# A change to a kernel

A Trainium2 kernel in raw Bass for eight cores. Each change is traced through the code before it is run; then its result is given, and at the end why.

## The inputs

From the reference program:

~~~python
kernel_name = 'mk_flamingo_gated_d1_seqx_r8_2c33f2'
~~~

The reference program's inputs, by name, type and shape, before any split over the cores:

~~~text
x: float32 [128, 64, 128]
ctx_1024: float32 [128, 64, 128]
mask_BxS2_ff1: float32 [128, 64]
g_xattn: float32 [1]
g_ffn: float32 [1]
L0_xattn_wq: float32 [128, 128]
L0_xattn_bq: float32 [128]
L0_xattn_wk: float32 [128, 128]
L0_xattn_bk: float32 [128]
L0_xattn_wv: float32 [128, 128]
L0_xattn_bv: float32 [128]
L0_ffn_gate_w: float32 [16, 128]
L0_ffn_expert_bias: float32 [16]
L0_ffn_w1: float32 [16, 128, 128]
L0_ffn_w2: float32 [16, 128, 128]
L0_ffn_w3: float32 [16, 128, 128]
L0_ffn_sw1: float32 [128, 128]
L0_ffn_sw2: float32 [128, 128]
L0_ffn_sw3: float32 [128, 128]
~~~

## The kernel

This version passes the check below. Parts that the changes do not touch are left out, as marked.

~~~python
from contextlib import ExitStack
import numpy as np
import concourse.bass as bass
from concourse import mybir
F32 = mybir.dt.float32
F32R = mybir.dt.float32r
F16 = mybir.dt.float16
U32 = mybir.dt.uint32
ALU = mybir.AluOpType
ACT = mybir.ActivationFunctionType
AX_X = mybir.AxisListType.X
CORES = 8
BATCH_ALL, SEQ, DIM = 128, 64, 128
HEADS, DH = 16, 8
EXPERTS, TOP_K = 16, 4
BATCH = BATCH_ALL // CORES
TOKENS = BATCH * SEQ
TILES = TOKENS // 128
QT = 256
QB, QTILES = QT // SEQ, QT // 128
QUARTERS = TOKENS // QT
PROJ = ((0, 1), (1, 2), (2, 4))
CHUNKS = ((0, 2), (2, 4))
GROUPS, GH = 4, 4
PAIRS = HEADS // 2
TERMS = 3
SROWS = TERMS * 32 + 2
KROWS = SROWS + 2
VCOLS = 2 * DH + 1
STEPS = EXPERTS + 1
RING = 4
GATE_GROUPS = ((0, 1), (1, 3), (3, 7), (7, 11), (11, EXPERTS))
WARM = 7
SHIFT = 16.0
SHIFT_PAIR = float(np.full(2, SHIFT, np.float16).view(np.float32)[0])
SCALE = float(1.0 / np.sqrt(DH))
EPS = 1e-5
NEVER = 1e30
PIECES = ((0, 3), (3, 8), (8, 13), (13, STEPS))
PACK_A = {"wk3": GROUPS * 96, "bk3": GROUPS, "ident": 128}
PACK_B = {"wq3": GROUPS * 96, "wv": DIM, "bq3": GROUPS, "head": GH, "tanh_in": 2, "bv": DIM, "ebias": EXPERTS,
          "ids": EXPERTS, "gateT": EXPERTS, "wq": DIM, "wk": DIM, "bq": 1, "bk": 1}
def attend(q, fill):
    def ahead(step, quarter, *batches):
        if quarter >= QUARTERS:
            return []
        return [(step, quarter * QB + b) for b in batches] if batches else [(step, quarter)]
# ... lines 48 to 66 left out
def schedule():
    s = [("ln1_stats", 0), ("ln1_scale", 0), ("k_fast", 0), ("xT", 0), ("ln1_stats", 1), ("q_fast", 0), ("diag", 0)]
    s += [("q_slow", 1), ("k_slow", 1), ("q_rest", 1), ("k_rest", 1), ("q_stack", 1), ("k_stack", 1), ("scores", 0)]
    s += [("scores", 1), ("w_high", 0), ("w_rest", 0), ("max", 0), ("max", 1), ("scores", 2), ("scores", 3)]
    s += [("w_high", 1), ("w_rest", 1), ("w_high", 2), ("w_rest", 2), ("k_slow", 2), ("max", 2), ("max", 3)]
    s += [("neg", 0), ("maxT", 0), ("ln1_scale", 1), ("k_rest", 2), ("small", 0), ("v", 0), ("v_sum", 0), ("xT", 1)]
    s += [("q_slow", 2), ("v_split", 0), ("diag", 1), ("q_rest", 2)]
    s += attend(0, {0: [("scores", 4), ("scores", 5), ("max", 4), ("max", 5)],
                    3: [("q_stack", 2), ("k_stack", 2), ("v", 1), ("v_sum", 1)], 5: [("v_split", 1)], 6: [("w2_load", 0)]})
    s += attend(1, {2: [("v", 2)], 3: [("v_sum", 2), ("w2_high", 0), ("v_split", 2), ("ln2_stats", 0), ("w2_high", 1),
                                       ("w2_high", 2)]})
    s += attend(2, {1: [("ln2_stats", 1), ("w2_rest", 0), ("w2_rest", 1), ("w2_rest", 2)],
                    2: [("ln2_scale", 0), ("ln2_scale", 1)],
                    3: [("x2T", 0), ("x2T", 1), ("x2_rest", 0), ("x2_rest", 1)]})
    s += attend(3, {0: [("logits", 0)] + [("router", 0, part) for part in range(6)], 1: [("pv", 10), ("pv", 11)],
                    2: [("w_high", 3), ("gexp", 0), ("silu_table", 0), ("up", 0, 0), ("router", 0, 6), ("router", 0, 7)],
                    3: [("norm", 5), ("up", 0, 1), ("gateT", 0)], 5: [("up", 1, 0)]})
    table = {(0, 0): [("w_rest", 3)], (0, 1): [("w2_high", 3), ("norm", TILES - 1), ("ln2_stats", 2)],
             (0, 2): [("ln2_scale", 2), ("ln2_stats", 3)], (0, 3): [("ln2_scale", 3), ("w2_rest", 3)],
             (0, 4): [("x2T", 2)], (0, 5): [("x2_rest", 2), ("x2T", 3)], (0, 6): [("x2_rest", 3)],
             (0, 8): [("logits", 1), ("router", 1, 0), ("router", 1, 1)], (0, 9): [("router", 1, 2), ("router", 1, 3)],
             (0, 10): [("router", 1, 4)], (0, 11): [("router", 1, 5)],
             (0, 12): [("gexp", 1), ("router", 1, 6), ("router", 1, 7)], (0, 15): [("gateT", 1)],
             (1, 4): [("y", 0)], (1, 6): [("out", 0)]}
    for c in range(len(CHUNKS)):
        for step in range(STEPS):
            s += table.get((c, step), []) + [("ffn", c, step)]
    return s + [("downs", 1), ("y", 1), ("out", 1)]
def after(eng, sem, count):
    if count > 0:
        eng.wait_ge(sem, count)
def build(nc, x, ctxT, mask, pack_a, pack_b, w1T, w2T, w3T, out):
    with ExitStack() as ctx:
        def sb(name, shape, dt=F32):
            return ctx.enter_context(nc.sbuf_tensor(name, shape, dt))
        def sem(name):
            return ctx.enter_context(nc.semaphore(name))
        def sems(name, n):
            return [sem(f"{name}{i}") for i in range(n)]
        x_t = x.rearrange("b s d -> (b s) d").rearrange("(t p) d -> p t d", p=128)
        out_t = out.rearrange("b s d -> (b s) d").rearrange("(t p) d -> p t d", p=128)
        mask_scr = nc.dram_tensor("mask_scr", [2, TOKENS], F16, kind="Internal").ap()
        q_scr, k_scr = (nc.dram_tensor(n, [128, 2, TOKENS], F16, kind="Internal").ap() for n in ("q_scr", "k_scr"))
        gate_scr = nc.dram_tensor("gate_scr", [EXPERTS, TOKENS], F32, kind="Internal").ap()
# ... lines 111 to 125 left out
        bearer = sb("bearer", [128, 1])
        w1_h, w1_l, w3_h, w3_l = (sb(n, [128, STEPS, 128], F32R) for n in ("w1_h", "w1_l", "w3_h", "w3_l"))
        w2_h, w2_l = (sb(n, [128, STEPS, 128], F32R) for n in ("w2_h", "w2_l"))
        x_s, xn, x1 = (sb(n, [128, TILES, DIM]) for n in ("x_s", "xn", "x1"))
# ... lines 130 to 134 left out
        LATE = TOKENS - QT * PROJ[0][1]
# ... lines 136 to 142 left out
        neg_max = sb("neg_max", [128, QUARTERS, 2, QB * GROUPS * 2], F16)
        maxT_s = sb("maxT_s", [2 * QB * GROUPS * 2, QUARTERS, 128], F16)
        probs, probs_h, probs_l = (sb(n, [128, RING, 512], dt)
                                   for n, dt in (("probs", F32), ("probs_h", F16), ("probs_l", F16)))
        prob, prob_h, prob_l = ([m[:, i, :] for i in range(RING)] for m in (probs, probs_h, probs_l))
        inv_sum = sb("inv_sum", [128, TILES, PAIRS, 2])
        x2_h, x2_l = sb("x2_h", [128, TOKENS], F32R), sb("x2_l", [128, TOKENS], F32R)
        lg, biased, chosen, masked, shifted, gexp, gate = (
            sb(n, [128, TILES, EXPERTS]) for n in ("lg", "biased", "chosen", "masked", "shifted", "gexp", "gate"))
        top8, top8_at = sb("top8", [128, TILES, 8]), sb("top8_at", [128, TILES, 8], U32)
        top_at = sb("top_at", [128, TILES, 8])
        hit = sb("hit", [128, TOP_K, TILES, EXPERTS])
        top, gsum, ginv = (sb(n, [128, TILES]) for n in ("top", "gsum", "ginv"))
        gateTr = xnT[0:EXPERTS, :]
        CH = QT * max(b - a for a, b in CHUNKS)
        gated_hid = prob[2:4]
        silu, hid = ([m[:, 2 * i:2 * i + 2, :].rearrange("p r n -> p (r n)").bitcast(F32) for i in range(2)]
                          for m in (probs_l, probs_h))
        u_h, u_l = ([sb(f"{n}{i}", [128, CH], F32R) for i in range(3)] for n in ("u_h", "u_l"))
        gate_b = sb("gate_b", [128, EXPERTS, CH])
        STAGED = 3 * STEPS * 128
        staged = gate_b.rearrange("p e t -> p (e t)")[:, EXPERTS * CH - STAGED:]
        w1_in, w3_in, w2_in = (staged[:, i * STEPS * 128:(i + 1) * STEPS * 128].rearrange("p (e i) -> p e i", i=128)
                               for i in range(3))
        yT = v_s.rearrange("p t d -> p (t d)")[:, 0:CH]
        bank = [ctx.enter_context(nc.psum_tensor(f"bank{i}", [128, 512], F32)) for i in range(8)]
        H1, H3, Y, O, W, M = (0, 1), (2, 4), (3, 5), 4, (5, 6), 7
        K_BANKS = (0, 1, 2, 3)
        Q_BANKS = (4, 5, 6, 0)
        KEY_BANKS = (None, 7, 4)
        V_BANKS = (3, 2, 2)
        X2_BANKS = (2, 7, 5, 6)
        OUT_BANKS = (6, 7)
        def out_bank(t):
            return Y[0] if t % 2 else O
        d_pack_a, d_pack_b, d_mask, d_mask_scr, d_mask_k = (
            sem(n) for n in ("d_pack_a", "d_pack_b", "d_mask", "d_mask_scr", "d_mask_k"))
        d_x, d_ctx, d_out = sems("d_x", len(CHUNKS)), sems("d_ctx", len(PROJ)), sem("d_out")
        d_w1, d_w3, d_w2 = sems("d_w1_", len(PIECES)), sems("d_w3_", len(PIECES)), sem("d_w2")
        d_q_scr, d_q, d_k_scr, d_k = sem("d_q_scr"), sem("d_q"), sem("d_k_scr"), sem("d_k")
        d_max, d_scr = sems("d_max", QUARTERS), sem("d_scr")
        d_gate = sems("d_gate", len(GATE_GROUPS))
        c_tanh, c_mask, c_id16, c_gate, c_bv = (
            sem(f"c_{n}") for n in ("tanh", "mask", "id16", "gate", "bv"))
        z_stack, z_v, z_ones = sem("z_stack"), sem("z_v"), sem("z_ones")
        w_hi, w_lo, w2_hi, w2_lo = (sem(n) for n in ("w_hi", "w_lo", "w2_hi", "w2_lo"))
        ln_stats, ln_mv, ln_ve, ln_rs, ln_neg, ln_shift, ln1_xn, ln2_x2 = (
            sem(f"ln_{n}") for n in ("stats", "mv", "ve", "rs", "neg", "shift", "xn", "x2"))
        z_half, z_warm = sem("z_half"), sem("z_warm")
        xT_t, xT_c = sem("xT_t"), sem("xT_c")
        k3_mm, k3_hi, k3_lo, q3_mm, q3_hi, q3_lo = (
            sem(n) for n in ("k3_mm", "k3_hi", "k3_lo", "q3_mm", "q3_hi", "q3_lo"))
        q_mm, q_hi, q_lo, k_mm, k_hi, k_lo = (sem(n) for n in ("q_mm", "q_hi", "q_lo", "k_mm", "k_hi", "k_lo"))
        v_mm, v_sum, v_hi, v_lo = (sem(n) for n in ("v_mm", "v_sum", "v_hi", "v_lo"))
        q_diagd, s_mm, s_max, s_neg, s_negl, m_t, m_c = (
            sem(f"a_{n}") for n in ("q_diagd", "s_mm", "s_max", "s_neg", "s_negl", "m_t", "m_c"))
        st_mm, p_exp, p_lo, pv_mm, o_inv, o_norm, x1_add = (
            sem(f"a_{n}") for n in ("st_mm", "p_exp", "p_lo", "pv_mm", "o_inv", "o_norm", "x1_add"))
        x2_t, x2_hi, x2_lo, lg_mm, r_chain, r_exp, g_done, g_t, g_c = (
            sem(f"r_{n}") for n in ("x2_t", "x2_hi", "x2_lo", "lg_mm", "chain", "exp", "done", "g_t", "g_c"))
        h1_mm, h3_mm, f_silu, f_hid, f_gated, f_uh, f_ul, w2_mm = (
            sem(f"f_{n}") for n in ("h1_mm", "h3_mm", "silu", "hid", "gated", "uh", "ul", "w2_mm"))
        y_c, y_t, y_out = sem("t_y_c"), sem("t_y_t"), sem("t_y_out")
        STACK = TERMS * 16
        LAST = STEPS * len(CHUNKS) - 1
        ROUTER, ROUTER_EXP = 13, 11
        def tiles(part):
            return range(part[0] * QTILES, part[1] * QTILES)
        def tile_slice(part):
            return slice(part[0] * QTILES, part[1] * QTILES)
        def cols(part):
            return slice(part[0] * QT, part[1] * QT)
        def width(part):
            return QT * (part[1] - part[0])
        def late(part):
            return slice(cols(part).start - width(PROJ[0]), cols(part).stop - width(PROJ[0]))
        def proj_of(q):
            return next(i for i, (a, b) in enumerate(PROJ) if a <= q < b)
        def chunk_of(q):
            return next(i for i, (a, b) in enumerate(CHUNKS) if a <= q < b)
        def expert(f):
            c, s = divmod(f, STEPS)
            return s - 1 if c == 0 else (s + 1) % STEPS - 1
        def gated_ready(eng, f):
            if expert(f) < 0:
                eng.wait_ge(f_hid, f + 1)
            else:
                eng.wait_ge(f_gated, gated(f + 1))
        def probs_done(eng, f):
            if f < 2:
                eng.wait_ge(pv_mm, 2 * TILES - RING + 2 * f + 2)
                eng.wait_ge(p_lo, 2 * TILES - 1 + f)
        def gated(f):
            return sum(expert(i) >= 0 for i in range(f))
        def v_view(m, t, b):
            return m[64 * b:64 * b + 64, t, :, b * VCOLS:b * VCOLS + 2 * DH]
        def v_rows(t, b):
            return v_s[64 * b:64 * b + 64, t, :].rearrange("p t (a d) -> p t a d", a=PAIRS)
        def half_tiles(c, half):
            a = CHUNKS[c][0] * QTILES + half * QTILES
            return slice(a, a + QTILES)
        def diag_slot(q):
            return slice(q % 2 * QB, q % 2 * QB + QB)
        def stack_batches(q):
            return q_stack[0:SROWS, :, q * QT:(q + 1) * QT].rearrange("r g (b n) -> r b g n", n=SEQ)
        def spread_maxima(eng, q):
            eng.wait_ge(m_c, q + 1)
            eng.dma_start(
                q_diag[SROWS:KROWS, diag_slot(q), :, :, :].rearrange("h b g (a j) s -> h (b g a) (j s)", j=2),
                maxT_s[:, q, :]).then_inc(d_max[q], 16)
        block = ctx.enter_context(nc.Block())
        @block.sync
        def _(sp):
            def load_x(i):
                sp.dma_start(x_s[:, tile_slice(CHUNKS[i]), :], x_t[:, tile_slice(CHUNKS[i]), :]).then_inc(d_x[i], 16)
            def load_ctx(i):
                sp.dma_start(ctx_s[:, cols(PROJ[i])], ctxT[:, cols(PROJ[i])]).then_inc(d_ctx[i], 16)
            def load_weights(n):
                a, b = PIECES[n]
                for w_in, w, landed in ((w1_in, w1T, d_w1[n]), (w3_in, w3T, d_w3[n])):
                    sp.dma_start(w_in[:, a:b, :], w.rearrange("p (e i) -> p e i", i=128)[:, a:b, :]).then_inc(landed, 16)
# ... lines 264 to 280 left out
            for step, n, *more in schedule():
                if step in ("q_rest", "k_rest"):
                    done, through, both, scr = (
                        (q_lo, d_q_scr, q_hl, q_scr) if step == "q_rest" else (k_lo, d_k_scr, k_hl, k_scr))
                    sp.wait_ge(done, n)
                    sp.dma_start(scr[:, :, cols(PROJ[n])], both[:, :, late(PROJ[n])]).then_inc(through, 16)
                if step in ("q_stack", "k_stack"):
# ... lines 288 to 300 left out
                if step == "gateT":
# ... lines 302 to 305 left out
                    for experts, landed in zip(GATE_GROUPS, d_gate):
# ... lines 307 to 311 left out
                        if n > 0:
                            sp.wait_ge(f_gated, EXPERTS * (n - 1) + group.stop)
                        sp.dma_start(gate_b[:, group, :], gate_scr[group, at].partition_broadcast(128)).then_inc(landed, 16)
                if step == "out":
                    for half in range(2):
# ... lines 317 to 321 left out
        def _(pe):
            frees = {}
            def take(i, semaphore, count):
                if i in frees:
                    pe.wait_ge(*frees[i])
                frees[i] = (semaphore, count)
                return bank[i]
            def down(f):
                c, s = divmod(f, STEPS)
                w = expert(f) + 1
                if s == 0:
                    take(Y[c], y_c, 2 * c + 2)
                if c == 0 and w in [a for a, _ in PIECES]:
                    pe.wait_ge(w2_lo, [a for a, _ in PIECES].index(w) + 1)
                pe.wait_ge(f_uh, f + 1)
                pe.matmul(bank[Y[c]][:, 0:CH], w2_h[:, w, :], u_h[f % 3][:, :], start=(s == 0), stop=False)
                pe.matmul(bank[Y[c]][:, 0:CH], w2_l[:, w, :], u_h[f % 3][:, :], start=False, stop=False)
                pe.wait_ge(f_ul, f + 1)
                pe.matmul(bank[Y[c]][:, 0:CH], w2_h[:, w, :], u_l[f % 3][:, :], start=False,
                          stop=(s == STEPS - 1)).then_inc(w2_mm, 1)
            taken = []
            def up(f, which):
                c, w = f // STEPS, expert(f) + 1
                at = cols(CHUNKS[c])
                if which == 0:
                    pe.wait_ge(x2_lo, CHUNKS[c][1])
                    if c == 0 and w in [a for a, _ in PIECES]:
                        pe.wait_ge(w_lo, 2 * [a for a, _ in PIECES].index(w) + 2)
                    dst, hi, lo, done = take(H1[f % 2], f_silu, f + 1), w1_h, w1_l, h1_mm
                else:
                    dst, hi, lo, done = take(H3[f % 2], f_hid, f + 1), w3_h, w3_l, h3_mm
                pe.matmul(dst[:, :], hi[:, w, :], x2_h[:, at], start=True, stop=False)
                pe.matmul(dst[:, :], lo[:, w, :], x2_h[:, at], start=False, stop=False)
                pe.matmul(dst[:, :], hi[:, w, :], x2_l[:, at], start=False, stop=True).then_inc(done, 1)
            pe.wait_ge(z_v, 1)
            for _ in range(WARM):
                pe.matmul(bank[M][:, :], v_l[:, 0, 0:4, :].rearrange("p a c -> p (a c)")[:, 0:128],
                          v_l.rearrange("p t a c -> p (t a c)")[:, 0:512], start=True, stop=True)
            for step, n, *more in schedule():
                if step == "k_fast":
                    pe.wait_ge(d_pack_a, 16)
                    pe.wait_ge(d_ctx[0], 16)
                    for g in range(GROUPS):
                        pe.matmul(take(K_BANKS[g], k3_lo, g + 1)[0:96, 0:width(PROJ[0])], wk3[:, 96 * g:96 * g + 96],
                                  ctx_s[:, cols(PROJ[0])], start=True, stop=True).then_inc(k3_mm, 1)
                if step == "q_fast":
                    pe.wait_ge(d_pack_b, 16)
                    pe.wait_ge(xT_c, 1)
                    for g in range(GROUPS):
                        pe.matmul(take(Q_BANKS[g], q3_lo, g + 1)[0:96, 0:width(PROJ[0])], wq3[:, 96 * g:96 * g + 96],
                                  xnT[:, cols(PROJ[0])], start=True, stop=True).then_inc(q3_mm, 1)
                if step == "xT":
                    pe.wait_ge(d_pack_a, 16)
                    pe.wait_ge(ln1_xn, n + 1)
                    dst = take(M, xT_c, n + 1)
                    for i, t in enumerate(tiles(CHUNKS[n])):
                        last = pe.transpose(dst[:, i * 128:(i + 1) * 128], xn[:, t, :], ident)
                    last.then_inc(xT_t, 1)
                if step == "q_slow":
                    pe.wait_ge(xT_c, chunk_of(PROJ[n][0]) + 1)
                    pe.matmul(take(H3[0], q_lo, n)[:, 0:width(PROJ[n])], wq, xnT[:, cols(PROJ[n])],
                              start=True, stop=True).then_inc(q_mm, 1)
                if step == "k_slow":
                    pe.wait_ge(d_ctx[n], 16)
                    pe.matmul(take(KEY_BANKS[n], k_lo, n)[:, 0:width(PROJ[n])], wk, ctx_s[:, cols(PROJ[n])],
                              start=True, stop=True).then_inc(k_mm, 1)
                if step == "v":
                    dst = take(V_BANKS[n], v_sum, n + 1)
                    for i, t in enumerate(tiles(PROJ[n])):
                        last = pe.matmul(dst[:, i * 128:(i + 1) * 128], ctx_s[:, t * 128:(t + 1) * 128], wv,
# ... lines 392 to 458 left out
                if step == "gateT":
                    pe.wait_ge(g_done, n + 1)
                    dst = take(M, g_c, n + 1)
                    for i, t in enumerate(tiles(CHUNKS[n])):
                        last = pe.transpose(dst[0:EXPERTS, i * 128:(i + 1) * 128], gate[:, t, :], ident)
                    last.then_inc(g_t, 1)
                if step == "ffn":
                    s, = more
                    f = STEPS * n + s
                    if (f, 0) not in taken:
                        up(f, 0)
                    if f >= 3 and f < LAST:
                        down(f - 3)
                    if (f, 1) not in taken:
# ... lines 473 to 479 left out
                if step == "out":
                    for half, i in enumerate(OUT_BANKS):
                        pe.wait_ge(y_c, 2 * n + half + 1)
                        dst = take(i, y_out, 2 * n + half + 1)
                        for j in range(QTILES):
                            t = half * QTILES + j
                            last = pe.transpose(dst[:, j * 128:(j + 1) * 128], yT[:, t * 128:(t + 1) * 128], ident)
                        last.then_inc(y_t, 1)
        @block.scalar
        def _(act):
            act.dma_start(pack_a_s[:, :], pack_a).then_inc(d_pack_a, 16)
            act.dma_start(pack_b_s[:, :], pack_b).then_inc(d_pack_b, 16)
            act.wait_ge(z_warm, 1)
            act.activation(warm[:, 1:2], warm[:, 0:1], ACT.Tanh)
            def round_u(f):
                gated_ready(act, f)
                after(act, w2_mm, f - 2)
                act.activation(u_h[f % 3][:, :], gated_hid[f % 2][:, :], ACT.Copy).then_inc(f_uh, 1)
            for step, n, *more in schedule():
                if step == "k_fast":
                    act.wait_ge(d_pack_a, 16)
                    for g in range(GROUPS):
                        act.wait_ge(k3_mm, g + 1)
                        act.activation(k_stack[0:96, g, cols(PROJ[0])], bank[K_BANKS[g]][0:96, 0:width(PROJ[0])],
                                       ACT.Identity, bias=bk3[0:96, g:g + 1]).then_inc(k3_hi, 1)
                if step == "xT":
                    act.wait_ge(xT_t, n + 1)
                    act.activation(xnT[:, cols(CHUNKS[n])], bank[M][:, :], ACT.Copy).then_inc(xT_c, 1)
                if step == "v_split":
                    part = PROJ[n]
                    act.wait_ge(z_v, 2)
                    act.wait_ge(v_sum, n + 1)
                    for b in range(2):
                        last = act.activation(v_view(v_h, tile_slice(part), b), v_rows(tile_slice(part), b), ACT.Copy)
                    last.then_inc(v_hi, 1)
                if step == "q_fast":
                    act.wait_ge(d_pack_b, 16)
                    for g in range(GROUPS):
                        act.wait_ge(q3_mm, g + 1)
                        act.activation(q_stack[0:96, g, cols(PROJ[0])], bank[Q_BANKS[g]][0:96, 0:width(PROJ[0])],
                                       ACT.Identity, bias=bq3[0:96, g:g + 1]).then_inc(q3_hi, 1)
                    act.activation(tanh_s[:, :], tanh_in, ACT.Tanh).then_inc(c_tanh, 1)
                if step == "w_high":
                    at = slice(*PIECES[n])
                    for w_in, hi, landed in ((w1_in, w1_h, d_w1[n]), (w3_in, w3_h, d_w3[n])):
                        act.wait_ge(landed, 16)
                        act.activation(hi[:, at, :], w_in[:, at, :], ACT.Copy).then_inc(w_hi, 1)
                if step == "w2_high":
                    at = slice(*PIECES[n])
                    act.wait_ge(d_w2, 16)
                    act.activation(w2_h[:, at, :], w2_in[:, at, :], ACT.Copy).then_inc(w2_hi, 1)
                if step in ("q_slow", "k_slow"):
                    mm, i, hi, bias, done = (
                        (q_mm, H3[0], q_h, bq, q_hi) if step == "q_slow" else (k_mm, KEY_BANKS[n], k_h, bk, k_hi))
                    act.wait_ge(mm, n)
                    act.activation(hi[:, late(PROJ[n])], bank[i][:, 0:width(PROJ[n])], ACT.Identity,
                                   bias=bias).then_inc(done, 1)
                if step == "maxT":
                    act.wait_ge(m_t, n + 1)
                    act.activation(maxT_s[:, n, :], bank[M][0:64, 0:64].bitcast(F16), ACT.Copy).then_inc(m_c, 1)
                    if n <= 1:
                        spread_maxima(act, n)
                if step == "st":
                    act.wait_ge(st_mm, n + 1)
                    after(act, p_lo, n + 1 - RING)
                    act.activation(prob[n % RING][:, :], bank[H1[n % 2]][:, :], ACT.Exp, scale=SCALE)
                    after(act, pv_mm, n + 1 - RING)
                    act.activation(prob_h[n % RING][:, :], bank[H1[n % 2]][:, :], ACT.Exp, scale=SCALE).then_inc(p_exp, 1)
                if step == "ln2_scale":
                    act.wait_ge(xT_t, chunk_of(n) + 1)
# ... lines 550 to 554 left out
                if step == "x2T":
                    act.wait_ge(x2_t, n + 1)
                    act.activation(x2_h[:, n * QT:(n + 1) * QT], bank[X2_BANKS[n]][:, 0:QT], ACT.Copy).then_inc(x2_hi, 1)
                if step == "gexp":
                    at = tile_slice(CHUNKS[n])
                    act.wait_ge(r_chain, ROUTER * n + ROUTER_EXP)
                    act.activation(gexp[:, at, :], shifted[:, at, :], ACT.Silu if n else ACT.Exp).then_inc(r_exp, 1)
                if step == "gateT":
                    act.wait_ge(g_t, n + 1)
                    act.wait_ge(q3_lo, GROUPS)
                    act.wait_ge(q_mm, len(PROJ) - 1)
                    act.activation(gateTr[:, cols(CHUNKS[n])], bank[M][0:EXPERTS, 0:CH], ACT.Copy).then_inc(g_c, 1)
                if step == "ffn":
                    f = STEPS * n + more[0]
                    probs_done(act, f)
                    act.wait_ge(h1_mm, f + 1)
                    after(act, f_hid, f - 1)
                    act.activation(silu[f % 2][:, :], bank[H1[f % 2]][:, :], ACT.Silu).then_inc(f_silu, 1)
                    if f > 0:
                        round_u(f - 1)
                if step == "downs":
                    round_u(LAST)
                if step == "silu_table":
                    act.activation(warm[:, 1:2], warm[:, 0:1], ACT.Silu)
                if step == "y":
                    act.wait_ge(w2_mm, STEPS * (n + 1))
                    act.wait_ge(c_tanh, 1)
                    act.wait_ge(v_lo, 2 * len(PROJ))
                    for half in range(2):
                        at = slice(half * QT, (half + 1) * QT)
                        after(act, y_t, 2 * (n - 1) + half + 1)
                        act.activation(yT[:, at], bank[Y[n]][:, at], ACT.Copy, scale=tanh_s[:, 1:2]).then_inc(y_c, 1)
        @block.vector
        def _(dve):
# ... lines 589 to 604 left out
            def normalise(part):
                dve.wait_ge(ln_rs, n_ln[0])
                for t in tiles(part):
                    last = dve.tensor_scalar(xn[:, t, :], x_s[:, t, :], mv[:, 0, t, 0:1], rs[:, 0, t:t + 1],
                                             ALU.subtract, ALU.mult)
                last.then_inc(ln1_xn, 1)
            n_chain = [0]
            def router(c, part):
                ts, nt = tile_slice(CHUNKS[c]), len(tiles(CHUNKS[c]))
                def link(ins):
                    ins.then_inc(r_chain, 1)
                    n_chain[0] += 1
                    dve.wait_ge(r_chain, n_chain[0])
                def over_tokens(a):
                    return a.unsqueeze(1).to_broadcast([128, nt, EXPERTS])
                def over_experts(a):
                    return a.unsqueeze(2).to_broadcast([128, nt, EXPERTS])
# ... lines 622 to 627 left out
                elif part == 1:
# ... lines 629 to 631 left out
                    link(last)
                elif part == 2:
                    dve.memset(bearer[:, 0:1], 0.0)
                    for t in tiles(CHUNKS[c]):
                        last = dve.max_index(top8_at[:, t, :], top8[:, t, :], biased[:, t, :])
                    link(last)
                    link(dve.tensor_copy(top_at[:, ts, :], top8_at[:, ts, :]))
                elif part == 3:
                    for j in range(TOP_K):
                        last = dve.tensor_tensor(hit[:, j, ts, :], over_tokens(ids), over_experts(top_at[:, ts, j]),
                                                 ALU.is_equal)
                    link(last)
                elif part == 4:
                    link(dve.tensor_reduce(chosen[:, ts, :], hit[:, :, ts, :].rearrange("p j t e -> p t e j"),
                                           AX_X, ALU.add))
                    link(dve.tensor_scalar(masked[:, ts, :], chosen[:, ts, :], -1.0, NEVER, ALU.add, ALU.mult))
                elif part == 5:
                    link(dve.tensor_tensor(masked[:, ts, :], masked[:, ts, :], lg[:, ts, :], ALU.add))
                    link(dve.tensor_reduce(top[:, ts], masked[:, ts, :], AX_X, ALU.max))
                    link(dve.scalar_tensor_tensor(shifted[:, ts, :], masked[:, ts, :], -1.0 if c else 0.0,
                                                  over_experts(top[:, ts]), ALU.add, ALU.subtract))
                elif part == 6:
                    dve.wait_ge(r_exp, c + 1)
                    if c > 0:
                        link(dve.tensor_tensor(masked[:, ts, :], shifted[:, ts, :], gexp[:, ts, :], ALU.subtract))
                        link(dve.reciprocal(masked[:, ts, :], masked[:, ts, :]))
                        link(dve.tensor_tensor(gexp[:, ts, :], gexp[:, ts, :], masked[:, ts, :], ALU.mult))
                elif part == 7:
                    link(dve.tensor_reduce(gsum[:, ts], gexp[:, ts, :], AX_X, ALU.add))
                    link(dve.reciprocal(ginv[:, ts], gsum[:, ts]))
                    dve.tensor_tensor(gate[:, ts, :], gexp[:, ts, :], over_experts(ginv[:, ts]), ALU.mult).then_inc(g_done, 1)
            def rest_u(f):
                dve.wait_ge(f_uh, f + 1)
                dve.tensor_tensor(u_l[f % 3][:, :], gated_hid[f % 2][:, :], u_h[f % 3][:, :].bitcast(F32),
                                  ALU.subtract).then_inc(f_ul, 1)
            for step, n, *more in schedule():
                if step == "k_fast":
                    dve.wait_ge(d_mask, 16)
                    dve.tensor_scalar(mask_s[:, :], mask_s[:, :], -1.0, 10000.0 / SCALE / SHIFT, ALU.add,
                                      ALU.mult).then_inc(c_mask, 1)
                    dve.wait_ge(c_mask, 1)
                    dve.tensor_copy(mask_h[:, :], mask_s[:, :]).then_inc(c_mask, 1)
                    dve.wait_ge(c_mask, 2)
                    dve.tensor_tensor(mask_l[:, :], mask_s[:, :], mask_h[:, :], ALU.subtract).then_inc(c_mask, 1)
                    dve.wait_ge(d_pack_a, 16)
                    for g in range(GROUPS):
                        at = k_stack[32:64, g, cols(PROJ[0])]
                        dve.wait_ge(k3_hi, g + 1)
                        dve.scalar_tensor_tensor(at, bank[K_BANKS[g]][32:64, 0:width(PROJ[0])], bk3[32:64, g:g + 1], at,
                                                 ALU.add, ALU.subtract).then_inc(k3_lo, 1)
                if step == "ln1_stats":
# ... lines 683 to 691 left out
                if step == "v_sum":
# ... lines 693 to 695 left out
                    dve.scalar_tensor_tensor(
                        v_s[:, tile_slice(part), :], bank[V_BANKS[n]][:, 0:width(part)].rearrange("p (t d) -> p t d", d=DIM),
                        tanh_s[:, 0:1], bv_s[:, :].unsqueeze(1).to_broadcast([128, len(tiles(part)), DIM]),
                        ALU.mult, ALU.add).then_inc(v_sum, 1)
                if step == "q_fast":
                    dve.wait_ge(d_pack_b, 16)
# ... lines 702 to 706 left out
                if step in ("q_rest", "k_rest"):
# ... lines 708 to 711 left out
                    dve.scalar_tensor_tensor(lo[:, at], bank[i][:, 0:width(PROJ[n])], bias, hi[:, at], ALU.add,
                                             ALU.subtract).then_inc(done, 1)
                if step == "diag":
                    if n < PROJ[0][1]:
# ... lines 716 to 724 left out
                if step == "small":
# ... lines 726 to 735 left out
                    dve.wait_ge(c_tanh, 1)
                    dve.tensor_scalar(bv_s[:, :], bv, tanh_s[:, 0:1], None, ALU.mult).then_inc(c_bv, 1)
                if step == "max":
                    dve.wait_ge(s_mm, n + 1)
                    dve.tensor_reduce(row_max[:, n, :, :], bank[W[n % 2]].rearrange("p (g a n) -> p g a n", g=GROUPS, a=2),
                                      AX_X, ALU.max).then_inc(s_max, 1)
                if step == "neg":
                    rows = row_max[:, n * QB:(n + 1) * QB, :, :].rearrange("p b g a -> p (b g a)")
                    dve.wait_ge(s_max, QB * (n + 1))
                    dve.tensor_scalar(neg_max[:, n, 0, :], rows, -1.0 / SHIFT, None, ALU.mult).then_inc(s_neg, 1)
                    dve.wait_ge(s_neg, n + 1)
                    dve.scalar_tensor_tensor(neg_max[:, n, 1, :], rows, -1.0 / SHIFT, neg_max[:, n, 0, :],
                                             ALU.mult, ALU.subtract).then_inc(s_negl, 1)
                if step == "norm":
                    o = bank[out_bank(n)][:, 0:PAIRS * 2 * VCOLS].rearrange("p (a b c) -> p a b c", a=PAIRS, b=2)
                    dve.wait_ge(pv_mm, 2 * n + 2)
                    dve.reciprocal(inv_sum[:, n, :, :], o[:, :, :, 2 * DH]).then_inc(o_inv, 1)
                    dve.wait_ge(o_inv, n + 1)
                    for j in range(2):
                        rows = slice(64 * j, 64 * j + 64)
                        for b in range(2):
                            dst = att[64 * b:64 * b + 64, n, :].rearrange("p (a j d) -> p a j d", a=PAIRS, j=2)
                            last = dve.tensor_tensor(
                                dst[:, :, j, :], o[rows, :, b, j * DH:(j + 1) * DH],
                                inv_sum[rows, n, :, b].unsqueeze(2).to_broadcast([64, PAIRS, DH]), ALU.mult)
                    last.then_inc(o_norm, 1)
                if step == "ln2_stats":
                    dve.wait_ge(x1_add, QTILES * (n + 1))
                    statistics(1, (n, n + 1), x1)
                    ts = tile_slice((n, n + 1))
                    dve.tensor_scalar(neg_mean[:, ts], mv[:, 1, ts, 0], -1.0, None, ALU.mult).then_inc(ln_neg, 1)
                if step == "x2_rest":
                    dve.wait_ge(x2_hi, n + 1)
                    at = slice(n * QT, (n + 1) * QT)
                    dve.tensor_tensor(x2_l[:, at], bank[X2_BANKS[n]][:, 0:QT], x2_h[:, at].bitcast(F32), ALU.subtract).then_inc(x2_lo, 1)
                if step == "router":
                    router(n, more[0])
                if step == "ffn":
                    s, = more
                    f = STEPS * n + s
                    probs_done(dve, f)
                    dve.wait_ge(h3_mm, f + 1)
                    dve.wait_ge(f_silu, f + 1)
                    if expert(f) < 0:
                        after(dve, f_ul, f - 1)
                        dst = gated_hid[f % 2]
                    else:
                        after(dve, f_gated, gated(f - 1))
                        dst = hid[f % 2]
                    dve.tensor_tensor(dst[:, :], silu[f % 2][:, :], bank[H3[f % 2]][:, :], ALU.mult).then_inc(f_hid, 1)
                    if f > 0:
                        rest_u(f - 1)
                if step == "downs":
                    rest_u(LAST)
                if step == "out":
                    for half, i in enumerate(OUT_BANKS):
                        at = half_tiles(n, half)
                        dve.wait_ge(y_t, 2 * n + half + 1)
                        dve.tensor_tensor(out_s[:, at, :], bank[i][:, 0:QT].rearrange("p (t d) -> p t d", d=DIM),
                                          x1[:, at, :], ALU.add).then_inc(y_out, 1)
        @block.gpsimd
        def _(pool):
            for m in (v_l, v_h):
                pool.memset(m.rearrange("p t a c -> p (t a c)").bitcast(F32), 0.0).then_inc(z_v, 1)
            pool.memset(mhalf[:, :], -0.5).then_inc(z_half, 1)
            pool.wait_ge(z_half, 1)
            n_ln = [0]
            def inverse_deviation(which, part):
                ts = tile_slice(part)
                n_ln[0] += 1
                pool.wait_ge(ln_ve, n_ln[0])
                pool.tensor_tensor(rs[:, which, ts], ve[:, which, ts], mhalf[:, 0:len(tiles(part))],
                                   ALU.pow).then_inc(ln_rs, 1)
            for step, n, *more in schedule():
                if step == "ln1_stats":
                    inverse_deviation(0, CHUNKS[n])
                if step == "ln2_stats":
                    inverse_deviation(1, (n, n + 1))
                    ts = tile_slice((n, n + 1))
                    pool.wait_ge(ln_rs, n_ln[0])
                    pool.wait_ge(ln_neg, n + 1)
                    pool.tensor_tensor(shift[:, ts], neg_mean[:, ts], rs[:, 1, ts], ALU.mult).then_inc(ln_shift, 1)
                if step == "xT" and n == 0:
                    pool.wait_ge(d_pack_a, 16)
                    pool.tensor_copy(id16[:, :], ident).then_inc(c_id16, 1)
                    pool.wait_ge(c_id16, 1)
                    for i, m in enumerate((q_stack, k_stack)):
                        pool.memset(m[TERMS * 32:KROWS, :, :].rearrange("r g t -> r (g t)").bitcast(F32),
                                    SHIFT_PAIR).then_inc(z_stack, 1)
                        pool.wait_ge(z_stack, i + 1)
                if step == "v_split":
                    at = tile_slice(PROJ[n])
                    pool.wait_ge(v_hi, n + 1)
                    for b in range(2):
                        pool.tensor_tensor(v_view(v_l, at, b), v_rows(at, b), v_view(v_h, at, b),
                                           ALU.subtract).then_inc(v_lo, 1)
                        pool.wait_ge(v_lo, 2 * n + b + 1)
                if step == "w_rest":
                    at = slice(*PIECES[n])
                    for i, (w_in, hi, lo) in enumerate(((w1_in, w1_h, w1_l), (w3_in, w3_h, w3_l))):
                        pool.wait_ge(w_hi, 2 * n + i + 1)
                        pool.tensor_tensor(lo[:, at, :], w_in[:, at, :], hi[:, at, :].bitcast(F32),
                                           ALU.subtract).then_inc(w_lo, 1)
                if step == "st":
                    pool.wait_ge(p_exp, n + 1)
                    after(pool, pv_mm, n + 1 - RING)
                    pool.tensor_tensor(prob_l[n % RING][:, :], prob[n % RING][:, :], prob_h[n % RING][:, :],
                                       ALU.subtract).then_inc(p_lo, 1)
                if step == "norm":
                    pool.wait_ge(o_norm, n + 1)
                    pool.tensor_tensor(x1[:, n, :], x_s[:, n, :], att[:, n, :], ALU.add).then_inc(x1_add, 1)
                if step == "ffn" and expert(STEPS * n + more[0]) >= 0:
                    f = STEPS * n + more[0]
                    e = expert(f)
                    for experts, landed in zip(GATE_GROUPS, d_gate):
                        if e == experts[0]:
                            pool.wait_ge(landed, 16 * (n + 1))
                    probs_done(pool, f)
                    pool.wait_ge(f_hid, f + 1)
                    after(pool, f_ul, f - 1)
                    pool.tensor_tensor(gated_hid[f % 2][:, :], hid[f % 2][:, :], gate_b[:, e, :], ALU.mult).then_inc(f_gated, 1)
def kernel(x, ctx_1024, mask_BxS2_ff1, g_xattn, g_ffn, L0_xattn_wq, L0_xattn_bq, L0_xattn_wk, L0_xattn_bk,
           L0_xattn_wv, L0_xattn_bv, L0_ffn_gate_w, L0_ffn_expert_bias, L0_ffn_w1, L0_ffn_w2, L0_ffn_w3,
           L0_ffn_sw1, L0_ffn_sw2, L0_ffn_sw3):
    import concourse.bacc as bacc
    from concourse.bass_utils import run_bass_kernel_spmd
    def turned(w, shared_w):
        w = np.concatenate([np.asarray(shared_w)[None], np.asarray(w)], 0)
        return w.transpose(2, 0, 1).reshape(w.shape[2], -1)
    def threefold(a):
        a = np.asarray(a).reshape(-1, GROUPS, 1, 32)
        return np.broadcast_to(a, (a.shape[0], GROUPS, TERMS, 32)).reshape(a.shape[0], -1)
    def spread(a):
        a = np.asarray(a).reshape(1, -1)
        return np.broadcast_to(a, (128, a.shape[1]))
    def padded(a):
        return np.concatenate([a, np.zeros((128 - a.shape[0], a.shape[1]), np.float32)], 0)
    rows = np.arange(SROWS)
    head_rows = np.where(rows[:, None] < 32 * TERMS, rows[:, None] % 32 // DH == np.arange(GH), True)
    parts = {
        "ident": np.eye(128, dtype=np.float32),
        "wk3": threefold(np.asarray(L0_xattn_wk).T), "wq3": threefold(np.asarray(L0_xattn_wq).T),
        "bk3": padded(threefold(np.asarray(L0_xattn_bk)[None]).reshape(GROUPS, -1).T),
        "bq3": padded(threefold(np.asarray(L0_xattn_bq)[None]).reshape(GROUPS, -1).T),
        "wq": np.asarray(L0_xattn_wq).T, "wk": np.asarray(L0_xattn_wk).T, "wv": np.asarray(L0_xattn_wv).T,
        "bq": np.asarray(L0_xattn_bq).reshape(DIM, 1), "bk": np.asarray(L0_xattn_bk).reshape(DIM, 1),
        "bv": spread(L0_xattn_bv), "ebias": spread(L0_ffn_expert_bias),
        "tanh_in": np.concatenate([spread(g_xattn), spread(g_ffn)], 1),
        "head": padded(head_rows.astype(np.float32)), "ids": spread(np.arange(EXPERTS, dtype=np.float32)),
        "gateT": np.asarray(L0_ffn_gate_w).T,
    }
    shared = {
        "pack_a": np.concatenate([parts[n] for n in PACK_A], 1),
        "pack_b": np.concatenate([parts[n] for n in PACK_B], 1),
        "w1T": turned(L0_ffn_w1, L0_ffn_sw1), "w2T": turned(L0_ffn_w2, L0_ffn_sw2),
        "w3T": turned(L0_ffn_w3, L0_ffn_sw3),
    }
    x, ctx_1024, mask = (np.asarray(a) for a in (x, ctx_1024, mask_BxS2_ff1))
    feeds = []
    for c in range(CORES):
        mine = slice(c * BATCH, (c + 1) * BATCH)
        own = {"x": x[mine], "ctxT": ctx_1024[mine].reshape(TOKENS, DIM).T, "mask": mask[mine]}
        feeds.append({name: np.ascontiguousarray(a) for name, a in {**own, **shared}.items()})
    nc = bacc.Bacc("TRN2", target_bir_lowering=False, num_devices=1)
    args = {name: nc.dram_tensor(f"in_{name}", a.shape, mybir.dt.from_np(a.dtype), kind="ExternalInput").ap()
            for name, a in feeds[0].items()}
    out = nc.dram_tensor("out_dram", (BATCH, SEQ, DIM), F32, kind="ExternalOutput").ap()
    build(nc, out=out, **args)
    arrays = [{f"in_{name}": a for name, a in f.items()} for f in feeds]
    r = run_bass_kernel_spmd(nc, arrays, core_ids=list(range(CORES)))
    return np.concatenate([r.results[c]["out_dram"] for c in range(CORES)], axis=0)
~~~

## The check

Each version is built for the chip and then run in the instruction-level simulator with its race detector on. The run must end, and the outputs must be finite and agree with the reference within bounds. A version can fail by a data race, a semaphore race, a deadlock, NaN or inf, wrong values, a read of memory that it has not written, or a refusal by the build. The simulator fills memory that was never written with NaN and refuses most reads of bytes that still belong to an earlier tile. The race detector takes semaphore waits and drains, with what follows from them, as order. Queue order serves between TensorE's matmuls and transposes, except in the row-tile case below; on another engine it does not order a compute instruction's write after an earlier compute instruction's read, whatever the distance. It also counts as data races, when nothing orders them, two engines on one PSUM bank and 32-partition quadrant, reads included; two matmuls from different row tiles of one tiling mode into one bank and quadrant; and two Pool instructions in which different Q7 cores both read or both write the same 16 partitions, the cores being counted from each operand's start partition. A wait on an engine's compute instruction covers its earlier compute instructions. Most reads of SBUF or PSUM bytes last written under another tensor's name are refused, padding included.

## Change 1, to the kernel above

~~~diff
--- before.py
+++ after.py
@@ -155,8 +155,7 @@
         top, gsum, ginv = (sb(n, [128, TILES]) for n in ("top", "gsum", "ginv"))
         gateTr = xnT[0:EXPERTS, :]
         CH = QT * max(b - a for a, b in CHUNKS)
-        gated_hid = prob[2:4]
-        silu, hid = ([m[:, 2 * i:2 * i + 2, :].rearrange("p r n -> p (r n)").bitcast(F32) for i in range(2)]
+        silu, gated = ([m[:, 2 * i:2 * i + 2, :].rearrange("p r n -> p (r n)").bitcast(F32) for i in range(2)]
                           for m in (probs_l, probs_h))
         u_h, u_l = ([sb(f"{n}{i}", [128, CH], F32R) for i in range(3)] for n in ("u_h", "u_l"))
         gate_b = sb("gate_b", [128, EXPERTS, CH])
@@ -166,13 +165,13 @@
                                for i in range(3))
         yT = v_s.rearrange("p t d -> p (t d)")[:, 0:CH]
         bank = [ctx.enter_context(nc.psum_tensor(f"bank{i}", [128, 512], F32)) for i in range(8)]
-        H1, H3, Y, O, W, M = (0, 1), (2, 4), (3, 5), 4, (5, 6), 7
+        H1, H3, Y, O, W, M = (0, 1), (2, 4, 6), (3, 5), 4, (5, 6), 7
         K_BANKS = (0, 1, 2, 3)
         Q_BANKS = (4, 5, 6, 0)
         KEY_BANKS = (None, 7, 4)
         V_BANKS = (3, 2, 2)
         X2_BANKS = (2, 7, 5, 6)
-        OUT_BANKS = (6, 7)
+        OUT_BANKS = (3, 7)
         def out_bank(t):
             return Y[0] if t % 2 else O
         d_pack_a, d_pack_b, d_mask, d_mask_scr, d_mask_k = (
@@ -200,8 +199,8 @@
             sem(f"a_{n}") for n in ("st_mm", "p_exp", "p_lo", "pv_mm", "o_inv", "o_norm", "x1_add"))
         x2_t, x2_hi, x2_lo, lg_mm, r_chain, r_exp, g_done, g_t, g_c = (
             sem(f"r_{n}") for n in ("x2_t", "x2_hi", "x2_lo", "lg_mm", "chain", "exp", "done", "g_t", "g_c"))
-        h1_mm, h3_mm, f_silu, f_hid, f_gated, f_uh, f_ul, w2_mm = (
-            sem(f"f_{n}") for n in ("h1_mm", "h3_mm", "silu", "hid", "gated", "uh", "ul", "w2_mm"))
+        h1_mm, h3_mm, f_silu, f_gated, f_u, f_uh, f_ul, w2_mm = (
+            sem(f"f_{n}") for n in ("h1_mm", "h3_mm", "silu", "gated", "u", "uh", "ul", "w2_mm"))
         y_c, y_t, y_out = sem("t_y_c"), sem("t_y_t"), sem("t_y_out")
         STACK = TERMS * 16
         LAST = STEPS * len(CHUNKS) - 1
@@ -223,16 +222,11 @@
         def expert(f):
             c, s = divmod(f, STEPS)
             return s - 1 if c == 0 else (s + 1) % STEPS - 1
-        def gated_ready(eng, f):
-            if expert(f) < 0:
-                eng.wait_ge(f_hid, f + 1)
-            else:
-                eng.wait_ge(f_gated, gated(f + 1))
         def probs_done(eng, f):
             if f < 2:
                 eng.wait_ge(pv_mm, 2 * TILES - RING + 2 * f + 2)
                 eng.wait_ge(p_lo, 2 * TILES - 1 + f)
-        def gated(f):
+        def gates(f):
             return sum(expert(i) >= 0 for i in range(f))
         def v_view(m, t, b):
             return m[64 * b:64 * b + 64, t, :, b * VCOLS:b * VCOLS + 2 * DH]
@@ -349,7 +343,7 @@
                         pe.wait_ge(w_lo, 2 * [a for a, _ in PIECES].index(w) + 2)
                     dst, hi, lo, done = take(H1[f % 2], f_silu, f + 1), w1_h, w1_l, h1_mm
                 else:
-                    dst, hi, lo, done = take(H3[f % 2], f_hid, f + 1), w3_h, w3_l, h3_mm
+                    dst, hi, lo, done = take(H3[f % 3], f_ul, f + 1), w3_h, w3_l, h3_mm
                 pe.matmul(dst[:, :], hi[:, w, :], x2_h[:, at], start=True, stop=False)
                 pe.matmul(dst[:, :], lo[:, w, :], x2_h[:, at], start=False, stop=False)
                 pe.matmul(dst[:, :], hi[:, w, :], x2_l[:, at], start=False, stop=True).then_inc(done, 1)
@@ -492,9 +486,9 @@
             act.wait_ge(z_warm, 1)
             act.activation(warm[:, 1:2], warm[:, 0:1], ACT.Tanh)
             def round_u(f):
-                gated_ready(act, f)
+                act.wait_ge(f_u, f + 1)
                 after(act, w2_mm, f - 2)
-                act.activation(u_h[f % 3][:, :], gated_hid[f % 2][:, :], ACT.Copy).then_inc(f_uh, 1)
+                act.activation(u_h[f % 3][:, :], bank[H3[f % 3]][:, :], ACT.Copy).then_inc(f_uh, 1)
             for step, n, *more in schedule():
                 if step == "k_fast":
                     act.wait_ge(d_pack_a, 16)
@@ -568,7 +562,10 @@
                     f = STEPS * n + more[0]
                     probs_done(act, f)
                     act.wait_ge(h1_mm, f + 1)
-                    after(act, f_hid, f - 1)
+                    if f > 1 and expert(f - 2) < 0:
+                        act.wait_ge(f_u, f - 1)
+                    elif f > 1:
+                        act.wait_ge(f_gated, gates(f - 1))
                     act.activation(silu[f % 2][:, :], bank[H1[f % 2]][:, :], ACT.Silu).then_inc(f_silu, 1)
                     if f > 0:
                         round_u(f - 1)
@@ -662,7 +659,7 @@
                     dve.tensor_tensor(gate[:, ts, :], gexp[:, ts, :], over_experts(ginv[:, ts]), ALU.mult).then_inc(g_done, 1)
             def rest_u(f):
                 dve.wait_ge(f_uh, f + 1)
-                dve.tensor_tensor(u_l[f % 3][:, :], gated_hid[f % 2][:, :], u_h[f % 3][:, :].bitcast(F32),
+                dve.tensor_tensor(u_l[f % 3][:, :], bank[H3[f % 3]][:, :], u_h[f % 3][:, :].bitcast(F32),
                                   ALU.subtract).then_inc(f_ul, 1)
             for step, n, *more in schedule():
                 if step == "k_fast":
@@ -773,18 +770,15 @@
                 if step == "ffn":
                     s, = more
                     f = STEPS * n + s
-                    probs_done(dve, f)
-                    dve.wait_ge(h3_mm, f + 1)
-                    dve.wait_ge(f_silu, f + 1)
-                    if expert(f) < 0:
-                        after(dve, f_ul, f - 1)
-                        dst = gated_hid[f % 2]
-                    else:
-                        after(dve, f_gated, gated(f - 1))
-                        dst = hid[f % 2]
-                    dve.tensor_tensor(dst[:, :], silu[f % 2][:, :], bank[H3[f % 2]][:, :], ALU.mult).then_inc(f_hid, 1)
                     if f > 0:
                         rest_u(f - 1)
+                    dve.wait_ge(h3_mm, f + 1)
+                    if expert(f) < 0:
+                        dve.wait_ge(f_silu, f + 1)
+                    else:
+                        dve.wait_ge(f_gated, gates(f + 1))
+                    h3 = bank[H3[f % 3]][:, :]
+                    dve.tensor_tensor(h3, (silu if expert(f) < 0 else gated)[f % 2][:, :], h3, ALU.mult).then_inc(f_u, 1)
                 if step == "downs":
                     rest_u(LAST)
                 if step == "out":
@@ -851,9 +845,9 @@
                         if e == experts[0]:
                             pool.wait_ge(landed, 16 * (n + 1))
                     probs_done(pool, f)
-                    pool.wait_ge(f_hid, f + 1)
-                    after(pool, f_ul, f - 1)
-                    pool.tensor_tensor(gated_hid[f % 2][:, :], hid[f % 2][:, :], gate_b[:, e, :], ALU.mult).then_inc(f_gated, 1)
+                    pool.wait_ge(f_silu, f + 1)
+                    after(pool, f_u, f - 1)
+                    pool.tensor_tensor(gated[f % 2][:, :], silu[f % 2][:, :], gate_b[:, e, :], ALU.mult).then_inc(f_gated, 1)
 def kernel(x, ctx_1024, mask_BxS2_ff1, g_xattn, g_ffn, L0_xattn_wq, L0_xattn_bq, L0_xattn_wk, L0_xattn_bk,
            L0_xattn_wv, L0_xattn_bv, L0_ffn_gate_w, L0_ffn_expert_bias, L0_ffn_w1, L0_ffn_w2, L0_ffn_w3,
            L0_ffn_sw1, L0_ffn_sw2, L0_ffn_sw3):
~~~

### Trace

1. The diff, hunk by hunk.
 - `gated_hid = prob[2:4]` goes. The buffers over `probs_l` and `probs_h` become `silu` and `gated`.
 - `H3` becomes `(2, 4, 6)`, and `OUT_BANKS` becomes `(3, 7)`. `X2_BANKS = (2, 7, 5, 6)` stays.
 - Semaphores: `f_hid` goes, `f_u` comes. `gated_ready` goes, and the function `gated` becomes `gates`.
 - PE: the h3 half of `up` takes `H3[f % 3]`, freed by `f_ul, f + 1`.
 - ACT: `round_u` waits for `f_u` and reads `bank[H3[f % 3]]`. The silu write waits for the reader of step f-2, on `f_u` or `f_gated`.
 - DVE: `rest_u` reads the bank. The ffn step runs `rest_u(f - 1)` first, then multiplies in place in the bank, incrementing `f_u`.
 - Pool: gates `silu` into `gated`, waiting for `f_silu` and `f_u, f - 1`.

2. Operand rules. `dve.tensor_tensor(h3, (silu if ... else gated)[f % 2][:, :], h3, ALU.mult)` has one SBUF and one PSUM input and an fp32 PSUM output. The Trainium skill's PSUM page allows one PSUM tensor input per VectorE instruction and 4-byte writes. `rest_u` likewise has one PSUM input. Pool touches only `silu`, `gated` and `gate_b`, all in SBUF. The operands are legal.

3. Does the SBUF reuse of `silu` and `gated` have its waits? Shared steps are f=0 and f=33, since `(16 + 1) % 17 - 1` is -1 there. At f=2, expert(0) is -1, so ACT waits `f_u >= 1`, the DVE read of `silu[0]`. At f=3, `gates(2)` is 1, which is the Pool read of `silu[1]` at f=1. At f=18, `gates(17)` is 16, the Pool read of step 16. Pool at f=3 waits `f_u >= 2`, the DVE read of `gated[1]` at f=1. For f<2, `probs_done` remains on ACT and Pool, the writers of the old probs memory; DVE no longer writes there, so its removed call has no remaining write to protect. These reuses are closed.

4. Are the bank accesses of one step ordered? PE's h3 matmuls finish (`h3_mm`), DVE multiplies after `dve.wait_ge(h3_mm, f + 1)`, ACT reads after `f_u >= f + 1`, and DVE reads after `f_uh >= f + 1`, which follows from that same `f_u`. PE's next matmul there, step f+3, takes the bank after `f_ul >= f + 1`. While ACT rounds step f-1, DVE works on another bank, because three banks rotate. No collision inside the ffn rotation itself.

5. Is there a cycle in the plain rotation? For f=4: ACT writes silu 4 after `f_gated >= gates(3)`, which is 2, then rounds step 3 after `f_u >= 4`. DVE runs `rest_u(3)`, then multiplies step 4. PE's `up(4, 1)` takes bank 4 after `f_ul >= 2`, which DVE gave at its ffn step 2. `down(1)` needs `f_uh` and `f_ul` of step 1, both earlier. No cycle here.

6. Output banks. In `out` 0, half 0 takes bank 3, last held by `Y[0]` with `y_c, 2`. ACT's `y` 0 reads of bank 3 precede `y_c` 2. Does the earlier transpose start at `y_c` 1 while ACT still reads the other half? `take` waits `frees[3]`, which is `(y_c, 2)`, so it does not. Chunk 1 accumulates in bank 5. `out` 1 finds `y_out, 1`, which DVE increments at `out` 0, after PE has issued half 0 there. This is closed.

7. Bank 6 now has two users during chunk 0: h3 for f = 2, 5, 8, ... and `X2_BANKS[3]`. What is their order? The loop is `s += table.get((c, step), []) + [("ffn", c, step)]`, so table entries precede the ffn step. The relevant order is: ffn 4; `x2_rest 2`, `x2T 3`; ffn 5; `x2_rest 3`; ffn 6. So the `x2T 3` transposes enter bank 6 before `up(5, 1)`, while `x2_rest 3` reads bank 6 on DVE only after DVE's own ffn 5.

8. PE into `x2T 3`: bank 6 was last taken by `up(2, 1)`, freed by `f_ul >= 3`. DVE gives this in ffn 3 through `rest_u(2)`, so PE proceeds and `x2_t` reaches 4. ACT's `x2T 3` copies bank 6 and brings `x2_hi` to 4.

9. DVE at ffn 5: `rest_u(4)` needs `f_uh >= 5`. ACT provides it in its ffn 5: silu 5 needs `h1_mm >= 6`, which `up(5, 0)` gives on bank 1, and `f_u >= 5` comes from DVE ffn 4. So `f_ul` reaches 5. DVE then stands at `dve.wait_ge(h3_mm, f + 1)`, needing 6.

10. Can PE give `h3_mm` 6? `up(5, 1)` calls `take(H3[2], f_ul, 6)`, that is bank 6, which first waits for whatever `x2T 3` registered. The PE lines for `x2T` are left out. The last reader of that bank in the printed code is `x2_rest`, with `.then_inc(x2_lo, 1)`, and every printed `take` registers the semaphore of the last reader (`q_lo, n`, `v_sum, n + 1`, `xT_c, n + 1`). The registered value is therefore expected to be `x2_lo >= 4`.

11. `x2_lo` 4 comes only from `x2_rest 3`, which sits on DVE after ffn 5. DVE waits for `h3_mm` 6, PE waits for `x2_lo` 4, and DVE can reach neither: a closed cycle. Could `up(5, 1)` have been issued earlier through `taken`? The schedule's `up` steps are only (0,0), (0,1) and (1,0). The printed `if (f, 1) not in taken:` thus leaves `up(5, 1)` at ffn 5. The lines after that test are left out, but nothing in the schedule moves it.

12. If the hidden `take` registered something weaker, such as `x2_hi`, the h3 matmuls of step 5 would overwrite bank 6 before `x2_rest 3` subtracts from it; that would be a race rather than a hang. Before the change bank 6 was not an h3 bank, so nothing between `x2T 3` and `x2_rest 3` needed it. `x2T 2` uses bank 5, which `Y[1]` takes only in chunk 1, and `x2T 1` uses bank 7; neither meets the new rotation.

13. Weighing: the in-place product and the buffer renaming are sound. The third h3 bank collides in schedule order with the `x2T 3` hold on bank 6. The queues stop on every schedule at ffn 5 of chunk 0: DVE on `h3_mm`, PE on `x2_lo`, with ACT and Pool soon behind. The forecast is a deadlock; a data race is the alternative only if the unseen `take` is weaker than its kin.

Verdict before the run: it deadlocks (chance of passing: 3 in 100).

### Result

The version deadlocked.

~~~text
DeadlockException: Deadlock detected!
simulate(): machine quiescent with 11 timeline(s) still parked — deadlock:
  Core 0: PE waits for DVE, DVE waits for PE.
  Core 0: PE is stuck at I-882 (Matmult, kernel.py:347): r_x2_lo (Sem190) is 3 and must be >= 4. DVE I-2082 (TensorTensor, kernel.py:767) would add 1, but comes 2 instructions after I-2079, where DVE is stuck.
  Core 0: DVE is stuck at I-2079 (EventSemaphore, just before kernel.py:781): f_h3_mm (Sem198) is 5 and must be >= 6. PE I-884 (Matmult, kernel.py:349) would add 1, but comes 2 instructions after I-882, where PE is stuck; 28 more instructions would add to it.
  Core 0: SP is stuck at I-115 (DMACopy, kernel.py:298): r_g_c (Sem196) is 1 and must be >= 2. ACT I-1610 (Activation, kernel.py:560) would add 1, but comes 38 instructions after I-1552, where ACT is stuck.
  Core 0: PL is stuck at I-2427 (EventSemaphore, just before kernel.py:850): f_silu (Sem199) is 6 and must be >= 7. ACT I-1553 (Activation, kernel.py:569) would add 1, but comes 1 instruction after I-1552, where ACT is stuck; 27 more instructions would add to it.
  Core 0: ACT is stuck at I-1552 (EventSemaphore, just before kernel.py:569): f_h1_mm (Sem197) is 6 and must be >= 7. PE I-889 (Matmult, kernel.py:349) would add 1, but comes 6 instructions after I-882, where PE is stuck; 27 more instructions would add to it.
~~~

## Trying a fix

Steps 9 to 11 found this. DVE I-2079 waits for `f_h3_mm` 6 while it is 5. PE I-882, the first matmul of `up(5, 1)`, waits for `r_x2_lo` 4 while it is 3, and DVE I-2082 would add that later. The repair must keep `x2T 3` off every h3 bank.

~~~diff
--- before.py
+++ after.py
@@ -171,5 +171,5 @@
         KEY_BANKS = (None, 7, 4)
         V_BANKS = (3, 2, 2)
-        X2_BANKS = (2, 7, 5, 6)
+        X2_BANKS = (2, 7, 5, 7)
         OUT_BANKS = (3, 7)
         def out_bank(t):
~~~

Bank 7 lies outside `H1`, `H3` and `Y`. Its last printed holder before `x2T 3` is `gateT 0`, and the message shows `r_g_c` at 1 already. `x2_rest 3` then precedes `logits 1`, `gateT 1` and `out 0`, so later takes of bank 7 can be met. `up(5, 1)` needs only `f_ul` 3. The remaining risk is the unprinted bank of `logits 1`: if it were bank 4, `f_ul` 8 would come too late. That looks unlikely. Chance of passing: 88 in 100.

The patched version passed the check.

The run confirms that bank 7 removes the cycle, and with it that `logits 1`, whose bank was a guess, meets no deadlock. The patch cures the fault, adds no wait to `up(5, 1)` and gives up no part of the change. "The repair must keep `x2T 3` off every h3 bank" is false: bank 2 is free again before `x2T 3` and next needed at ffn 6, after `x2_rest 3`. The patched version was not run on a chip.

## Why change 1 failed

Each engine runs its queue in program order, so an instruction behind an unmet wait cannot run. Two queues that each wait for a count from behind the other's wait both stop.

Before the change `H3` was `(2, 4)`. No ffn step in chunk 0 took bank 6, so `x2_rest 3` could stand after ffn 5.

A chip would hang too: these are real semaphore waits, and the Trainium skill's page on debugging hangs counts unsatisfiable waits as a cause.

The trace in hindsight. Steps 7 to 11 decided it, by the real cause. Step 12 is false in one point: with `x2_hi` registered, the overwrite by `up(5, 1)` would not race with `x2_rest 3`, because DVE waits for `h3_mm` 6 in ffn 5 before it reaches `x2_rest 3`. That read would be ordered after the overwrite and would take wrong values. A race would come instead from DVE's in-place product of step 5 and its `x2_rest 3`, which reads bank 6 with no wait for that product; ACT's `round_u(5)` and `x2_rest 3`, which both read bank 6, are not ordered either.

Step 4 is right that the ffn rotation has no collision, but its last reason is false. While ACT rounds step f-1, DVE does not work on another h3 bank: its ffn step f begins with `rest_u(f - 1)`, which waits for `f_uh >= f`, and only then multiplies step f. That wait keeps the two apart, not the third bank.

Step 10 guessed the hidden `take` of `x2T`, and step 11 rested partly on hidden lines after `if (f, 1) not in taken:`. The result confirms both, which closes step 12's alternative. The patched version has no sharing of bank 6 between `x2T 3` and h3.

To carry over. When a PSUM bank joins a rotation, list every other holder of that bank in schedule order, and check that the instruction releasing each hold stands on its queue before any instruction that waits, directly or through other queues, for the rotation's next use.
